# A change to a kernel

A Trainium2 kernel in raw Bass. Each change is traced through the code before it is run; then its result is given, and at the end why.

## The kernel

This version passes the check below. Parts that the changes do not touch are left out, as marked.

~~~python
from contextlib import ExitStack
import numpy as np
import concourse.bass as bass
from concourse import mybir
F32 = mybir.dt.float32
BF16 = mybir.dt.bfloat16
I32 = mybir.dt.int32
ALU = mybir.AluOpType
ACT = mybir.ActivationFunctionType
AX = mybir.AxisListType.X
P = 128
NB, T, D = 8, 256, 128
NTOK = NB * T
NT = NTOK // P
EPS = 1e-5
NE, F, CAP = 16, 512, 128
NF = F // P
GROW = D + NE
AROW = 132
ROWS = 96
MASKED = -1e30
RING = 4
TWO_ONES = float(np.array([0x3F803F80], np.uint32).view(np.float32)[0])
NPAIRS = 15
WRING = 4
XRING = 4
K_PART = (0, 0, 0, 1, 1, 2)
Q_PART = (0, 1, 2, 0, 1, 0)
class Layer:
# ... lines 30 to 39 left out
        def put(slot, *step):
            misc.setdefault(slot, []).append(step)
# ... lines 42 to 69 left out
    def slots(self):
        for t in range(self.first, self.last + 1):
            s = t if 0 <= t < NB * self.U else None
            m = t - self.shift
            m = m if 0 <= m < NB * self.U else None
            g = t - self.shift - 2
            g = g // self.GU - 1 if g >= self.GU and g % self.GU == 0 and g // self.GU <= NB * self.NG else None
            yield s, m, g, self.misc.get(t, [])
L0, L1 = Layer("l0", 16, True), Layer("l1", 8, False)
WEIGHTS = {}
def lay_columns():
    at = 0
    for name, width in (
        ("wq", D), ("wq_swap", D), ("wk", D), ("wk_swap", D), ("wv", D), ("rope", 2 * T),
        ("ident", P), ("wo", D), ("cw1", D), ("cw2", D // 2), ("cw3", D // 4), ("cw4", P), ("twist", D),
        ("gw1", D // 2), ("gw2", D // 4), ("gw3", P), ("bv", D),
        ("nw", D), ("rb", NE), ("rw", NE), ("fb1", NE * NF), ("cols", 16), ("iota", P), ("emask", NE),
        ("kval", 2), ("bits", 1 + NPAIRS),
    ):
        WEIGHTS[name] = (at, at + width)
        at += width
    return at
NW = lay_columns()
NW_FIRST = WEIGHTS["wo"][1]
COLS = {n: i for i, n in enumerate(("cb1", "cb2", "cb3", "cb4", "gb1", "gb2", "gb3", "range", "bq", "bk", "slot"))}
NCB = 128 + 512 + 512 + 128 + 128
def build_program(nc, xT_in, xtok_in, w_in, lowrank_in, cb_in, bits_in, ew_in, out):
    ctx = ExitStack()
    with ctx:
        def sb(name, shape, dt=F32):
            return ctx.enter_context(nc.sbuf_tensor(name, shape, dt))
        def sem(name):
            return ctx.enter_context(nc.semaphore(name))
        bank = [ctx.enter_context(nc.psum_tensor(f"bank{i}", [P, 512], F32)) for i in range(8)]
        score_bank, turned_bank, value_bank, misc_bank = bank[0:2], bank[2:4], bank[4:6], bank[6:8]
        parts_dram = {L.name: nc.dram_tensor(f"parts_{L.name}", [NB, 3, 2, P, T], BF16, kind="Internal").ap() for L in (L0, L1)}
        maxes_dram = {L.name: nc.dram_tensor(f"maxes_{L.name}", [NB, 2, L.H, T], BF16, kind="Internal").ap() for L in (L0, L1)}
        rows_dram = nc.dram_tensor("rows", [NTOK, GROW], F32, kind="Internal").ap()
        acc_dram = [nc.dram_tensor(f"acc{i}", [NTOK, AROW], F32, kind="Internal").ap() for i in range(2)]
# ... lines 109 to 114 left out
        x1T = sb("x1T", [P, NTOK])
        xf = xT0
        x2 = sb("x2", [P, NT, D])
        lowrank = x2[:].rearrange("p t c -> p (t c)")[:, 0:12 * D]
        x2T = x1T
# ... lines 120 to 130 left out
        shared = qst_all[:].rearrange("p r h i t -> p (r h i t)").bitcast(F32)
# ... lines 132 to 136 left out
        probsT = sb("probsT", [P, 8, 512])
# ... lines 138 to 142 left out
        stats = sb("stats", [P, 2, 4, 6])
        mv = sb("mv", [P, 2, 4, 2])
# ... lines 145 to 148 left out
        def qk_of(L, b):
            return qk[:, b % 2]
        def W(name):
            a, b = WEIGHTS[name]
            return w[:, a:b]
        def col(name, rows=P):
            a = WEIGHTS["cols"][0] + COLS[name]
            return w[0:rows, a:a + 1]
        ident = W("ident")
        identb, maskq, maskk = cb[:, 0:128], cb[:, 128:640], cb[:, 640:1152]
        same_expert, earlier = cb[:, 1152:1280], cb[:, 1280:1408]
        s_first, s_late, s_init_pool, s_init_dve, s_zero = sem("s_first"), sem("s_late"), sem("s_init_pool"), sem("s_init_dve"), sem("s_zero")
        S = {}
# ... lines 162 to 166 left out
                S[L.name, "stacked", r] = sem(f"stacked{r}_{L.name}")
                S[L.name, "maxrows", r] = sem(f"maxrows{r}_{L.name}")
        dve_self, act_self, pool_self = sem("dve_self"), sem("act_self"), sem("pool_self")
        f_z, f_act, f_T, f_x, f_gf, f_gact, f_coef, f_r, f_stats, f_rstd, f_norm, f_tr, f_ev = (sem("f_" + n) for n in (
            "z", "act", "T", "x", "gf", "gact", "coef", "r", "stats", "rstd", "norm", "tr", "ev"))
        c_w, c_ev, f_pad = sem("c_w"), sem("c_ev"), sem("f_pad")
        NCHUNK, CH = 4, 512
        hid1 = shared[:, 0:NCHUNK * CH].rearrange("p (c t) -> p c t", c=NCHUNK)
        hid2 = probsT[:, 0:NCHUNK, :]
        tanh = shared[:, NCHUNK * CH:2 * NCHUNK * CH].rearrange("p (c t) -> p c t", c=NCHUNK)
        gsum = sb("gsum", [P, NB])
        gh1, gh2, gt = sb("gh1", [P, NB]), sb("gh2", [P, NB]), sb("gt", [P, NB])
        halfb = sb("halfb", [P, 2])
        coefA, coefB = sb("coefA", [P, NB]), sb("coefB", [P, 2])
        m_ms, m_rr, m_xn, m_tr, m_ev, m_log, m_L, m_z, m_exp, m_probs, m_rows, m_LT, m_cnt, m_tot, m_base, m_tot2, m_base2, m_oh, m_pos, m_idx = (
            sem("m_" + n) for n in ("ms", "rr", "xn", "tr", "ev", "log", "L", "z", "exp", "probs", "rows", "LT", "cnt",
                                    "tot", "base", "tot2", "base2", "oh", "pos", "idx"))
        m_count = sem("m_count")
# ... lines 185 to 195 left out
        LT = sb("LT", [P, 2, P])
# ... lines 197 to 220 left out
        def _(sp):
# ... lines 222 to 238 left out
            def unstacked(L, b):
                sp.wait_ge(S[L.name, "split"], b + 1)
                if b >= 1:
                    sp.wait_ge(S[L.name, "written"], 16 * b)
                sp.dma_start(parts_dram[L.name][b].rearrange("a s f t -> f (a s) t"),
                             parts[:, b % 2].rearrange("p a s t -> p (a s) t")).then_inc(S[L.name, "written"], 16)
# ... lines 245 to 258 left out
            def max_rows(L, b):
                r = b % RING
                sp.wait_ge(S[L.name, "misc_read"], L.number["max", b] + 1)
                sp.dma_start(maxes_dram[L.name][b].rearrange("a h t -> h a t"), maxT[0:L.H, r])\
                  .then_inc(S[L.name, "maxwritten"], 16)
                sp.wait_ge(S[L.name, "maxwritten"], 16 * (b + 1))
                for h in range(L.halves):
                    sp.dma_start(qst[r][h][ROWS:ROWS + 2, :, :], maxes_dram[L.name][b, :, 8 * h:8 * h + 8, :])\
                      .then_inc(S[L.name, "maxrows", r], 16)
# ... lines 268 to 293 left out
        def _(pe):
            mm = nc.tensor.matmul
            tr = nc.tensor.transpose
            def attention(L, xT, wq, wk, wv):
                U, sems = L.U, lambda n: S[L.name, n]
                def misc(step):
                    n = L.number[step]
                    if n >= 2:
                        pe.wait_ge(sems("misc_read"), n - 1)
                    return misc_bank[n % 2]
# ... lines 304 to 326 left out
                def turned_unit(m):
# ... lines 328 to 335 left out
                    K = ROWS + 2
# ... lines 337 to 417 left out
            def compose():
                pe.wait_ge(s_late, 64)
                for i in range(3):
                    for c in range(2):
                        at = (2 * i + c) * 2 * D
                        v_f, u_f = lowrank[:, at:at + D], lowrank[:, at + D:at + 2 * D]
                        x = mm(value_bank[0][:, i * D:i * D + D], v_f, u_f, start=(c == 0), stop=(c == 1))
                x.then_inc(c_w, 1)
            pe.wait_ge(s_first, 48)
            pe.wait_ge(s_init_pool, 1)
            pe.wait_ge(s_init_dve, 1)
            attention(L0, xT0, (W("wq"), W("wq_swap")), (W("wk"), W("wk_swap")), W("wv"))
            pe.wait_ge(S["l0", "misc_read"], L0.nmisc)
            pe.wait_ge(S["l0", "exped"], NB * L0.U)
            pe.wait_ge(S["l0", "maxed"], NB * L0.U)
            pe.wait_ge(S["l0", "copied"], NB * L0.NG)
            n = 0
            for cyc in range(3):
                for layer in range(4):
                    for c in range(NCHUNK):
                        sl = slice(c * CH, c * CH + CH)
                        if n >= 4:
                            pe.wait_ge(f_act, n - 3)
                        o = bank[n % 4]
                        if layer == 0:
                            if cyc > 0:
                                pe.wait_ge(f_x, NCHUNK * (cyc - 1) + c + 1)
                            else:
                                pe.wait_ge(f_pad, 1)
                            x = mm(o[:], W("cw1"), (x1T if cyc == 0 else xf)[:, sl], start=True, stop=True)
                        else:
                            pe.wait_ge(f_act, n - 3)
                            src = (hid1, hid2, hid2)[layer - 1]
                            if layer == 1:
                                x = mm(o[0:64, :], W("cw2"), src[:, c, :], start=True, stop=True)
                            elif layer == 2:
                                x = mm(o[64:96, :], W("cw3"), src[:, c, :], start=True, stop=True)
                            else:
                                x = mm(o[:], W("cw4"), src[:, c, :], start=True, stop=True)
                        x.then_inc(f_z, 1)
                        n += 1
                    if layer == 0:
                        for c in range(NCHUNK):
                            if cyc > 0:
                                pe.wait_ge(f_x, NCHUNK * (cyc - 1) + c + 1)
                            mm(bank[4 + c][:], W("twist"), (x1T if cyc == 0 else xf)[:, c * CH:c * CH + CH],
                               start=True, stop=True).then_inc(f_T, 1)
                if cyc == 0:
                    pe.wait_ge(f_act, n)
                    for i, (wn, src, m_) in enumerate((("gw1", gsum, 64), ("gw2", gh1, 32), ("gw3", gh2, 128))):
                        pe.wait_ge(f_gf, 1) if i == 0 else pe.wait_ge(f_gact, i)
                        mm(bank[0][0:m_, 0:NB], W(wn), src[:], start=True, stop=True).then_inc(f_r, 1)
                    pe.wait_ge(f_gact, 3)
            for c in range(NCHUNK):
                pe.wait_ge(f_x, NCHUNK * 3 + c + 1)
                for i in range(4):
                    x = tr(bank[c][:, i * P:i * P + P], xf[:, c * CH + i * P:c * CH + i * P + P], ident)
                x.then_inc(f_tr, 1)
            for c in range(NCHUNK):
                pe.wait_ge(f_norm, c + 1)
                for i in range(4):
                    x = tr(bank[4 + c][:, i * P:i * P + P], x2[:, 4 * c + i, :], ident)
                x.then_inc(f_tr, 1)
            pe.wait_ge(f_ev, 4)
            attention(L1, x2T, (lr[:, 0, :], lr[:, 1, :]), None, lr[:, 2, :])
            pe.wait_ge(S["l1", "misc_read"], L1.nmisc)
            pe.wait_ge(S["l1", "exped"], NB * L1.U)
            pe.wait_ge(S["l1", "maxed"], NB * L1.U)
            pe.wait_ge(S["l1", "copied"], NB * L1.NG)
            for c in range(4):
                pe.wait_ge(m_xn, 4 * c + 4)
# ... lines 489 to 501 left out
            for i in range(2):
                pe.wait_ge(m_cnt, i + 1)
                mm(bank[6][:, 0:1], same_expert, cnt[:, 0:1], start=True, stop=True).then_inc(m_count, 1)
            with pe.Fori(0, NPAIRS) as i:
                pe.wait_ge(m_cnt, i + 3)
                mm(bank[6][:, 0:3], same_expert, cnt[:], start=True, stop=True).then_inc(m_count, 1)
            pe.wait_ge(m_tot, 1)
            mm(bank[7][:, 2:4], earlier, tot[:], start=True, stop=False, skip_group_check=True)
            mm(bank[7][:, 3:4], same_expert, tot[:, 0:1], start=False, stop=True, skip_group_check=True)
            mm(bank[7][:, 0:1], same_expert, gcount[:], start=True, stop=True, skip_group_check=True).then_inc(m_base, 1)
            pe.wait_ge(m_tot2, 1)
            mm(bank[7][:, 2:4], earlier, tot2[:], start=True, stop=False, skip_group_check=True)
            mm(bank[7][:, 3:4], same_expert, tot2[:, 0:1], start=False, stop=True, skip_group_check=True).then_inc(m_base2, 1)
            for e in range(NE):
                pe.wait_ge(m_oh, e + 1)
# ... lines 517 to 523 left out
            def turn_tokens(e):
                pe.wait_ge(e_g[e % XRING], 16 * (e // XRING + 1))
                if e >= 2:
                    pe.wait_ge(e_xtc, e - 1)
                tr(bank[e % 2][:, 0:P], xe[e % XRING][:, 0:D], ident).then_inc(e_xt, 1)
            turn_tokens(0)
            for e in range(NE):
# ... lines 531 to 549 left out
        def _(dve):
            v = nc.vector
            steps_done = [0]
            def settle(ins):
                ins.then_inc(dve_self, 1)
                steps_done[0] += 1
                dve.wait_ge(dve_self, steps_done[0])
            def attention(L):
                U, sems = L.U, lambda n: S[L.name, n]
                def own_max(n):
# ... lines 560 to 568 left out
                    else:
                        dst, src = nm[:, 1, 4 * g + 2 * k - 2:4 * g + 2 * k], o.rearrange("p (h k) -> p h k", k=T)
                    v.tensor_reduce(dst, src, AX, ALU.max, negate=True).then_inc(sems("maxed"), 1)
                def ready(step):
                    n = L.number[step]
                    dve.wait_ge(sems("misc_ready"), n + 1)
                    return misc_bank[n % 2]
                def read(ins):
                    ins.then_inc(sems("misc_read"), 1)
                def step(kind, b):
# ... lines 579 to 589 left out
                    if kind in ("q", "k"):
                        if L.causal:
                            if b >= 2:
                                dve.wait_ge(sems("split"), b - 1)
                            read(v.tensor_tensor(rot[:, b % 2, "qk".index(kind)], o2,
                                                 W("rope").rearrange("p (i c) -> p i c", i=2), ALU.mult))
                        else:
                            if b >= 1:
                                dve.wait_ge(sems("split"), b)
                            v.tensor_scalar(qk[:, b % 2, 0, :], o2[:, 0], col("bq"), None, ALU.add)
                            read(v.tensor_scalar(qk[:, b % 2, 1, :], o2[:, 1], col("bk"), None, ALU.add))
# ... lines 601 to 630 left out
                    elif kind == "proj_in":
                        read(v.tensor_copy(headsF[:, b % 2, :], o[:, 0:T]))
                    elif kind == "add":
                        read(v.tensor_tensor(res[:, b % 2], o[:, 0:T].rearrange("p (i c) -> p i c", i=2), x0[:, 2 * b:2 * b + 2, :], ALU.add))
                        dve.wait_ge(sems("misc_read"), L.number[kind, b] + 1)
                        norm_stats(b)
                    elif kind == "turn":
                        read(v.tensor_copy(x1T[:, b * T:b * T + T], o[:, 0:T]))
                def norm_stats(b):
                    for i in range(2):
                        x = v.bn_stats(stats[:, b % 2, i, :], res[:, b % 2, i, :])
                    settle(x)
                    for i in range(2):
                        x = v.bn_aggr(mv[:, b % 2, i, :], stats[:, b % 2, i, :])
                    x.then_inc(sems("stats"), 1)
                for s, m, g, steps in L.slots():
                    if L is L0 and s == L.U:
# ... lines 648 to 663 left out
            v.memset(mhalf[:], -0.5).then_inc(s_init_dve, 1)
            dve.wait_ge(s_first, 48)
            dve.wait_ge(s_init_pool, 1)
            dve.wait_ge(s_init_dve, 1)
            attention(L0)
            dve.wait_ge(S["l0", "misc_read"], L0.nmisc)
            v.tensor_reduce(gsum[:], x1T[:].rearrange("p (b t) -> p b t", t=T), AX, ALU.add).then_inc(f_gf, 1)
            dve.wait_ge(f_gf, 1)
            dve.wait_ge(f_gact, 3)
            v.tensor_scalar(coefA[:], gt[:], coefB[:, 1:2], 0.1, ALU.mult, ALU.add).then_inc(f_coef, 1)
            dve.wait_ge(f_coef, 1)
            for cyc in range(3):
                for c in range(NCHUNK):
                    sl = slice(c * CH, c * CH + CH)
                    dve.wait_ge(f_act, 16 * cyc + 13 + c)
                    for i in range(2):
                        x = v.tensor_scalar(tanh[:, c, i * T:i * T + T], tanh[:, c, i * T:i * T + T], coefB[:, 0:1],
                                            coefA[:, 2 * c + i:2 * c + i + 1], ALU.mult, ALU.add)
                    settle(x)
                    dve.wait_ge(f_T, NCHUNK * cyc + c + 1)
                    settle(v.tensor_tensor(tanh[:, c, :], bank[4 + c][:], tanh[:, c, :], ALU.mult))
                    x = v.tensor_tensor(xf[:, sl], (x1T if cyc == 0 else xf)[:, sl], tanh[:, c, :], ALU.add)
                    x.then_inc(f_x, 1)
            for c in range(NCHUNK):
                sl = slice(c * CH, c * CH + CH)
                dve.wait_ge(f_x, 8 + c + 1)
                v.tensor_tensor(xf[:, sl], xf[:, sl], x1T[:, sl], ALU.add).then_inc(f_x, 1)
            for c in range(NCHUNK):
                dve.wait_ge(f_tr, c + 1)
                if c >= 2:
                    dve.wait_ge(f_rstd, c - 1)
                for i in range(4):
                    x = v.bn_stats(stats[:, c % 2, i, :], bank[c][:, i * P:i * P + P])
                settle(x)
                for i in range(4):
                    x = v.bn_aggr(mv[:, c % 2, i, :], stats[:, c % 2, i, :])
                x.then_inc(f_stats, 1)
                dve.wait_ge(f_rstd, c + 1)
                for i in range(4):
                    x = v.tensor_scalar(x2[:, 4 * c + i, :], bank[c][:, i * P:i * P + P], mv[:, c % 2, i, 0:1],
                                        rstd[:, c % 2, i:i + 1], ALU.subtract, ALU.mult)
                x.then_inc(f_norm, 1)
            dve.wait_ge(f_norm, 4)
            for r in range(RING):
                x = v.memset(vst["l1"][r][:, :, :, L1.DH:L1.DH + 1], 1.0)
            settle(x)
            attention(L1)
            dve.wait_ge(S["l1", "normed"], NB)
            for t in range(NT):
                x = v.tensor_tensor_reduce(shared[:, t * D:t * D + D], x3[:, t, :], x3[:, t, :], 1.0, 0.0, ALU.mult, ALU.add, ms[:, t:t + 1])
            x.then_inc(m_ms, 1)
            dve.wait_ge(m_rr, 1)
            for t in range(NT):
                v.scalar_tensor_tensor(out=rows[:, t, 0:D], in0=x3[:, t, :], scalar=rr[:, t:t + 1], in1=W("nw"),
                                       op0=ALU.mult, op1=ALU.mult).then_inc(m_xn, 1)
            dve.wait_ge(m_log, 1)
            v.tensor_tensor(logit[:], bank[4][:, 0:NT * NE].rearrange("p (t e) -> p t e", e=NE),
# ... lines 721 to 726 left out
            settle(v.reciprocal(lrec[:], lsum[:]))
            v.tensor_tensor(rows[:, :, D:GROW], lz[:], lrec[:].unsqueeze(2).to_broadcast([P, NT, NE]), ALU.mult).then_inc(m_probs, 1)
            dve.wait_ge(m_LT, 1)
            settle(v.tensor_copy(LT[:].rearrange("p h j -> p (h j)"), bank[5][:, 0:2 * P]))
# ... lines 731 to 740 left out
            with dve.Fori(0, NPAIRS) as i:
# ... lines 742 to 747 left out
                dve.wait_ge(dve_self, i * 4 + (done + 2))
                v.tensor_scalar(inc[:], nhits[:], W("bits")[:, bass.ds(i + 1, 1)], None, ALU.mult).then_inc(dve_self, 1)
                dve.wait_ge(dve_self, i * 4 + (done + 3))
                v.scalar_tensor_tensor(out=cand[:], in0=bits[:, bass.ds(i * 3 + 4, 3)], scalar=inc[:], in1=found[:].to_broadcast([P, 3]),
# ... lines 752 to 788 left out
            for e in range(NE):
                v.tensor_scalar(ohe[:, e], oh[:], W("emask")[:, e:e + 1], None, ALU.mult).then_inc(m_oh, 1)
            for q in range(4):
                dve.wait_ge(m_pos, q + 1)
                x = v.tensor_scalar(le[:, 4 * q:4 * q + 4, :], bank[q][:].rearrange("p (e j) -> p e j", j=P), col("slot"), None, ALU.is_le)
            settle(x)
            settle(v.tensor_reduce(cntj[:], le, AX, ALU.add))
            v.scalar_tensor_tensor(out=idx[:], in0=bank[4][:, 0:NE], scalar=float(P), in1=cntj[:], op0=ALU.mult, op1=ALU.add).then_inc(m_idx, 1)
            for i in range(2):
                v.memset(yg[i][:, D:AROW], 0.0)
            def weigh(e):
                dve.wait_ge(e_y, e + 1)
                if e >= 2:
                    dve.wait_ge(e_add[e % 2], 16 * (e // 2))
                gate = xe[e % XRING][:, D + e:D + e + 1]
                v.tensor_copy(yg[e % 2][:, D:D + 1], gate)
                v.tensor_scalar(yg[e % 2][:, 0:D], bank[4 + e % 2][:, 0:D], gate, None, ALU.mult).then_inc(e_yg, 1)
            for e in range(NE + 1):
                if e < NE:
# ... lines 808 to 829 left out
            for t in range(NT):
                v.tensor_scalar(x0[:, t, :], acc[1][:, t, 0:D], fmv[:, t, 0:1], frstd[:, t:t + 1], ALU.subtract, ALU.mult).then_inc(d_norm, 1)
        @block.scalar
        def _(act):
            a = nc.scalar
            own = [0]
            def settle(ins):
                ins.then_inc(act_self, 1)
                own[0] += 1
                act.wait_ge(act_self, own[0])
            def attention(L):
                sems = lambda n: S[L.name, n]
                for s, m, g, steps in L.slots():
                    if m is not None:
                        act.wait_ge(sems("turned"), m + 1)
                        if m >= L.ring:
                            act.wait_ge(sems("pv"), (m - L.ring) // L.GU + 1)
                        a.activation(probsT[:, m % L.ring, :], turned_bank[m % 2][:], ACT.Exp, scale=float(L.DH) ** -0.5)\
                         .then_inc(sems("exped"), 1)
                    if g is not None:
                        b = g // L.NG
                        act.wait_ge(sems("pv"), g + 1)
                        if b >= 2:
                            act.wait_ge(sems("misc_read"), L.number["heads1" if L.causal else "heads0", b - 2] + 1)
                        a.copy(headsT[:, b % 2, g % L.NG, :], value_bank[g % 2][:, 0:T]).then_inc(sems("copied"), 1)
                    for kind, b in steps:
                        if kind == "split":
                            if L.causal:
                                act.wait_ge(sems("added"), b + 1)
                            else:
                                act.wait_ge(sems("misc_read"), L.number["q", b] + 1)
                            if b >= 2:
                                act.wait_ge(sems("written"), 16 * (b - 1))
                            a.copy(parts[:, b % 2, 0], qk_of(L, b)).then_inc(sems("kept"), 1)
                            act.wait_ge(sems("rest"), b + 1)
                            a.copy(parts[:, b % 2, 1], left[:, b % 2]).then_inc(sems("kept"), 1)
            attention(L0)
            act.wait_ge(s_late, 64)
            act.wait_ge(S["l0", "misc_read"], L0.nmisc)
            n = 0
            for cyc in range(3):
                for layer in range(4):
                    for c in range(NCHUNK):
                        act.wait_ge(f_z, n + 1)
                        o = bank[n % 4]
                        if layer == 0:
                            a.activation(hid1[:, c, :], o[:], ACT.Gelu, bias=col("cb1")).then_inc(f_act, 1)
                        elif layer == 1:
                            if cyc == 0 and c == 0:
                                act.wait_ge(f_pad, 1)
                            a.activation(hid2[0:64, c, :], o[0:64, :], ACT.Gelu, bias=col("cb2", 64)).then_inc(f_act, 1)
                        elif layer == 2:
                            a.activation(hid2[64:96, c, :], o[64:96, :], ACT.Gelu, bias=col("cb3")[64:96]).then_inc(f_act, 1)
                        else:
                            if cyc > 0:
                                act.wait_ge(f_x, NCHUNK * (cyc - 1) + c + 1)
                            a.activation(tanh[:, c, :], o[:], ACT.Tanh, bias=halfb[:, 0:1], scale=0.5).then_inc(f_act, 1)
                        n += 1
                if cyc == 0:
                    for i, (dst, m_, f, bname, sc) in enumerate((
                            (gh1, 64, ACT.Gelu, "gb1", 1.0 / T), (gh2, 32, ACT.Gelu, "gb2", 1.0), (gt, 128, ACT.Tanh, None, 0.5))):
                        act.wait_ge(f_r, i + 1)
                        a.activation(dst[0:m_, :], bank[0][0:m_, 0:NB], f, bias=halfb[:, 1:2] if bname is None else col(bname, m_),
                                     scale=sc).then_inc(f_gact, 1)
            for c in range(NCHUNK):
                act.wait_ge(f_tr, NCHUNK + c + 1)
                a.copy(x2T[:, c * CH:c * CH + CH], bank[4 + c][:]).then_inc(f_ev, 1)
            attention(L1)
            for c in range(4):
                act.wait_ge(m_tr, c + 1)
                a.copy(x2T[:, c * CH:c * CH + CH], bank[c][:]).then_inc(m_ev, 1)
            act.wait_ge(m_z, 1)
            a.activation(lz[:], lz[:], ACT.Exp).then_inc(m_exp, 1)
            for e in range(NE):
                act.wait_ge(e_h, e + 1)
                if e >= 2:
                    act.wait_ge(e_y, e - 1)
                for f in range(NF):
                    i = WEIGHTS["fb1"][0] + e * NF + f
# ... lines 909 to 911 left out
        def _(pool):
            gp = nc.gpsimd
            own = [0]
            def settle(ins):
                ins.then_inc(pool_self, 1)
                own[0] += 1
                pool.wait_ge(pool_self, own[0])
            def attention(L):
                sems = lambda n: S[L.name, n]
                for _, _, _, steps in L.slots():
                    for kind, b in steps:
                        if kind == "split":
                            if L.causal:
                                pool.wait_ge(sems("misc_read"), L.number["k", b] + 1)
                                gp.tensor_tensor(qk_of(L, b), rot[:, b % 2, :, 0, :], rot[:, b % 2, :, 1, :], ALU.add)\
                                  .then_inc(sems("added"), 1)
                            pool.wait_ge(sems("kept"), 2 * b + 1)
                            gp.tensor_tensor(left[:, b % 2], qk_of(L, b), parts[:, b % 2, 0], ALU.subtract).then_inc(sems("rest"), 1)
                            pool.wait_ge(sems("kept"), 2 * b + 2)
                            gp.tensor_tensor(parts[:, b % 2, 2], left[:, b % 2], parts[:, b % 2, 1], ALU.subtract).then_inc(sems("split"), 1)
                        if kind == "norm":
                            rsqrt(b, sems("stats"), sems("rstd"), 2)
            def rsqrt(b, ready, done, n):
                pool.wait_ge(ready, b + 1)
                settle(gp.tensor_scalar(vpe[:, b % 2, 0:n], mv[:, b % 2, 0:n, 1], EPS, None, ALU.add))
                gp.tensor_tensor(rstd[:, b % 2, 0:n], vpe[:, b % 2, 0:n], mhalf[:, 0:n], ALU.pow).then_inc(done, 1)
            settle(gp.memset(kst_all[ROWS:ROWS + 2].rearrange("p r i t -> p (r i t)").bitcast(F32), TWO_ONES))
            settle(gp.memset(ones_t[:], 1.0))
            settle(gp.memset(vst_all[:], 0.0))
            gp.memset(vst_all[:, :, :, :, L0.DH:L0.DH + 1], 1.0).then_inc(s_init_pool, 1)
            pool.wait_ge(s_init_dve, 1)
            attention(L0)
            pool.wait_ge(S["l0", "pv"], NB * L0.NG)
            pool.wait_ge(S["l0", "rstd"], NB)
            gp.memset(hid2[64:P], 0.0).then_inc(f_pad, 1)
            for c in range(NCHUNK):
                rsqrt(c, f_stats, f_rstd, 4)
            attention(L1)
            pool.wait_ge(m_ms, 1)
            settle(gp.tensor_scalar(rr[:], ms[:], 1.0 / D, EPS, ALU.mult, ALU.add))
            gp.tensor_tensor(rr[:], rr[:], mhalf[:], ALU.pow).then_inc(m_rr, 1)
            pool.wait_ge(m_idx, 1)
            pool.wait_ge(m_rows, 16)
            pool.wait_ge(s_zero, 16 * 16)
            def gather(e):
                gp.indirect_dma_start(out=xe[e % XRING][:], out_offset=None, in_=rows_dram,
                                      in_offset=bass.IndirectOffsetOnAxis(ap=idx[:, e:e + 1], axis=0)).then_inc(e_g[e % XRING], 16)
# ... lines 959 to 969 left out
            settle(gp.tensor_scalar(frstd[:], fmv[:, :, 1], EPS, None, ALU.add))
            gp.tensor_tensor(frstd[:], frstd[:], mhalf[:], ALU.pow).then_inc(d_rstd, 1)
    return nc
def kernel(**inputs):
# ... lines 974 to 978 left out
    X = x["L0_attn_X"].reshape(NTOK, D)
    wt = np.zeros((P, NW), f32)
    def put(name, a):
        s = WEIGHTS[name][0]
        wt[:a.shape[0], s:s + a.shape[1]] = a
# ... lines 984 to 992 left out
    angles = np.arange(T, dtype=f32)[None, :] * theta[:, None]
    feat = rows0 % dh
    put("rope", np.concatenate([np.cos(angles)[feat // 2], np.sin(angles)[feat // 2] * np.where(feat % 2, 1, -1)[:, None]], 1).astype(f32))
    put("ident", np.eye(P, dtype=f32))
    put("cw1", x["L0_ffn_cn_w1"])
    put("cw2", x["L0_ffn_cn_w2"])
    put("cw3", x["L0_ffn_cn_w3"])
    cw4 = np.zeros((P, P), f32)
    cw4[64:96] = x["L0_ffn_cn_w4"]
    put("cw4", cw4)
    tw = np.zeros((D, D), f32)
    for blk, (src, sign) in enumerate(((2, 1), (3, -1), (0, -1), (1, 1))):
        for i in range(32):
            tw[src * 32 + i, blk * 32 + i] = sign
    put("twist", tw)
    put("gw1", x["L0_ffn_gc_w1"])
    put("gw2", x["L0_ffn_gc_w2"])
    put("gw3", np.broadcast_to(x["L0_ffn_gc_w3"], (D // 4, P)))
    H, DH, R = L1.H, L1.DH, 32
    lowrank = np.zeros((P, 3, 2, 2, D), f32)
    for i, n in enumerate("qkv"):
        U, V = x["L1_attn_U" + n], x["L1_attn_V" + n]
# ... lines 1015 to 1021 left out
    put("bv", np.broadcast_to(x["L1_attn_bv"].reshape(1, D), (P, D)))
    put("nw", np.broadcast_to(x["L1_ffn_norm_weight"][None], (P, D)))
    put("rb", np.broadcast_to(x["L1_ffn_router_bias"][None], (P, NE)))
    put("rw", x["L1_ffn_router_weight"].T)
    put("fb1", x["L1_ffn_fc1_bias"].reshape(NE, NF, P).transpose(2, 0, 1).reshape(P, -1))
    cols = np.zeros((P, 16), f32)
    for n, a in (("cb1", x["L0_ffn_cn_b1"]), ("cb2", x["L0_ffn_cn_b2"]), ("cb3", x["L0_ffn_cn_b3"]),
                 ("cb4", np.broadcast_to(x["L0_ffn_cn_b4"], (P,))), ("gb1", x["L0_ffn_gc_b1"]), ("gb2", x["L0_ffn_gc_b2"]),
                 ("gb3", np.broadcast_to(x["L0_ffn_gc_b3"], (P,))), ("range", np.broadcast_to(x["L0_ffn_adaptive_range"], (P,))),
                 ("bq", x["L1_attn_bq"].T.reshape(-1)), ("bk", x["L1_attn_bk"].T.reshape(-1)), ("slot", np.arange(P, dtype=f32))):
        cols[:a.shape[0], COLS[n]] = a
    cols[:, COLS["cb3"]] = 0
    cols[64:96, COLS["cb3"]] = x["L0_ffn_cn_b3"]
    put("cols", cols)
    put("iota", np.broadcast_to(np.arange(P, dtype=f32)[None], (P, P)))
    part = np.arange(P)
    put("emask", (part[:, None] % NE == np.arange(NE)[None]).astype(f32))
    put("kval", np.stack([part // NE, part // NE + 8], 1).astype(f32))
    low = np.arange(2 * NPAIRS - 2, -1, -2)
# ... lines 1041 to 1044 left out
    maskq = np.tile(np.where(k > q, MASKED, 0.0), (1, 4))
    maskk = np.tile(np.where(q > k, MASKED, 0.0), (1, 4))
    same = (q % NE == k % NE)
    earlier = same & (q // NE < k // NE)
# ... lines 1049 to 1058 left out
    args = [nc.dram_tensor(n, a.shape, mybir.dt.from_np(a.dtype), kind="ExternalInput").ap() for n, a in arrays.items()]
    out = nc.dram_tensor("out_0", (NTOK, D), F32, kind="ExternalOutput").ap()
# ... lines 1061 to 1064 left out
~~~

## The check

Each version is built for the chip and then run in the instruction-level simulator with its race detector on. The run must end, and the outputs must be finite and agree with the reference within bounds. A version can fail by a data race, a semaphore race, a deadlock, NaN or inf, wrong values, a read of memory that it has not written, or a refusal by the build. The simulator fills memory that was never written with NaN and refuses most reads of bytes that still belong to an earlier tile.

## Change 1, to the kernel above

~~~diff
--- before.py
+++ after.py
@@ -76,12 +76,26 @@
             g = g // self.GU - 1 if g >= self.GU and g % self.GU == 0 and g // self.GU <= NB * self.NG else None
             yield s, m, g, self.misc.get(t, [])
 L0, L1 = Layer("l0", 16, True), Layer("l1", 8, False)
+NCHUNK, CH = 4, 512
+CYCLES = 3
+def network_steps():
+    steps = []
+    for cyc in range(CYCLES):
+        names = ["z1 0", "z1 1", "z1 2", "z1 3", "g 0", "z2 0", "twist 0", "z2 1", "twist 1", "z3 0", "g 1", "twist 2",
+                 "z3 1", "g 2", "z4 0", "z4 1", "twist 3", "z4 2", "z4 3"]
+        for name in names:
+            kind, i = name.split()
+            if kind != "g" or cyc == 0:
+                steps.append((kind, cyc, int(i)))
+    return steps
+NETWORK = network_steps()
+Z_NUMBER = {st: n for n, st in enumerate(st for st in NETWORK if st[0][0] == "z")}
 WEIGHTS = {}
 def lay_columns():
     at = 0
     for name, width in (
         ("wq", D), ("wq_swap", D), ("wk", D), ("wk_swap", D), ("wv", D), ("rope", 2 * T),
-        ("ident", P), ("wo", D), ("cw1", D), ("cw2", D // 2), ("cw3", D // 4), ("cw4", P), ("twist", D),
+        ("ident", P), ("wo", D), ("cw1", D), ("cw2", D // 2), ("cw3", D // 2), ("cw4", 2 * P), ("twist", D),
         ("gw1", D // 2), ("gw2", D // 4), ("gw3", P), ("bv", D),
         ("nw", D), ("rb", NE), ("rw", NE), ("fb1", NE * NF), ("cols", 16), ("iota", P), ("emask", NE),
         ("kval", 2), ("bits", 1 + NPAIRS),
@@ -170,10 +184,8 @@
         f_z, f_act, f_T, f_x, f_gf, f_gact, f_coef, f_r, f_stats, f_rstd, f_norm, f_tr, f_ev = (sem("f_" + n) for n in (
             "z", "act", "T", "x", "gf", "gact", "coef", "r", "stats", "rstd", "norm", "tr", "ev"))
         c_w, c_ev, f_pad = sem("c_w"), sem("c_ev"), sem("f_pad")
-        NCHUNK, CH = 4, 512
-        hid1 = shared[:, 0:NCHUNK * CH].rearrange("p (c t) -> p c t", c=NCHUNK)
-        hid2 = probsT[:, 0:NCHUNK, :]
-        tanh = shared[:, NCHUNK * CH:2 * NCHUNK * CH].rearrange("p (c t) -> p c t", c=NCHUNK)
+        hid1, tanh, moved, hid2, hid3 = (shared[:, at * CH:(at + n) * CH].rearrange("p (c t) -> p c t", t=CH)
+                                         for at, n in ((0, 4), (4, 4), (8, 4), (12, 2), (14, 2)))
         gsum = sb("gsum", [P, NB])
         gh1, gh2, gt = sb("gh1", [P, NB]), sb("gh2", [P, NB]), sb("gt", [P, NB])
         halfb = sb("halfb", [P, 2])
@@ -431,52 +443,50 @@
             pe.wait_ge(S["l0", "exped"], NB * L0.U)
             pe.wait_ge(S["l0", "maxed"], NB * L0.U)
             pe.wait_ge(S["l0", "copied"], NB * L0.NG)
-            n = 0
-            for cyc in range(3):
-                for layer in range(4):
-                    for c in range(NCHUNK):
-                        sl = slice(c * CH, c * CH + CH)
-                        if n >= 4:
-                            pe.wait_ge(f_act, n - 3)
-                        o = bank[n % 4]
-                        if layer == 0:
-                            if cyc > 0:
-                                pe.wait_ge(f_x, NCHUNK * (cyc - 1) + c + 1)
-                            else:
-                                pe.wait_ge(f_pad, 1)
-                            x = mm(o[:], W("cw1"), (x1T if cyc == 0 else xf)[:, sl], start=True, stop=True)
-                        else:
-                            pe.wait_ge(f_act, n - 3)
-                            src = (hid1, hid2, hid2)[layer - 1]
-                            if layer == 1:
-                                x = mm(o[0:64, :], W("cw2"), src[:, c, :], start=True, stop=True)
-                            elif layer == 2:
-                                x = mm(o[64:96, :], W("cw3"), src[:, c, :], start=True, stop=True)
-                            else:
-                                x = mm(o[:], W("cw4"), src[:, c, :], start=True, stop=True)
-                        x.then_inc(f_z, 1)
-                        n += 1
-                    if layer == 0:
-                        for c in range(NCHUNK):
-                            if cyc > 0:
-                                pe.wait_ge(f_x, NCHUNK * (cyc - 1) + c + 1)
-                            mm(bank[4 + c][:], W("twist"), (x1T if cyc == 0 else xf)[:, c * CH:c * CH + CH],
-                               start=True, stop=True).then_inc(f_T, 1)
-                if cyc == 0:
-                    pe.wait_ge(f_act, n)
-                    for i, (wn, src, m_) in enumerate((("gw1", gsum, 64), ("gw2", gh1, 32), ("gw3", gh2, 128))):
-                        pe.wait_ge(f_gf, 1) if i == 0 else pe.wait_ge(f_gact, i)
-                        mm(bank[0][0:m_, 0:NB], W(wn), src[:], start=True, stop=True).then_inc(f_r, 1)
-                    pe.wait_ge(f_gact, 3)
+            pe.wait_ge(f_pad, 1)
+            for kind, cyc, i in NETWORK:
+                x_now = x1T if cyc == 0 else xf
+                if kind in ("z1", "twist") and cyc > 0:
+                    pe.wait_ge(f_x, NCHUNK * (cyc - 1) + i + 1)
+                if kind == "twist":
+                    if cyc == 0 and i == 3:
+                        pe.wait_ge(f_gact, 3)
+                    mm(bank[4 + i][:], W("twist"), x_now[:, i * CH:i * CH + CH], start=True, stop=True).then_inc(f_T, 1)
+                elif kind == "g":
+                    name, src, rows_ = (("gw1", gsum, 64), ("gw2", gh1, 32), ("gw3", gh2, P))[i]
+                    if i == 0:
+                        pe.wait_ge(f_gf, NB)
+                    else:
+                        pe.wait_ge(f_gact, i)
+                    mm(bank[7][0:rows_, 0:NB], W(name), src[:], start=True, stop=True).then_inc(f_r, 1)
+                else:
+                    n = Z_NUMBER[kind, cyc, i]
+                    o = bank[n % 4]
+                    if n >= 4:
+                        pe.wait_ge(f_act, n - 3)
+                    if kind == "z1":
+                        x = mm(o[:], W("cw1"), x_now[:, i * CH:i * CH + CH], start=True, stop=True)
+                    elif kind == "z2":
+                        pe.wait_ge(f_act, Z_NUMBER["z1", cyc, 2 * i + 1] + 1)
+                        for j in range(2):
+                            x = mm(o[64 * j:64 * j + 64, :], W("cw2"), hid1[:, 2 * i + j, :], start=True, stop=True)
+                    elif kind == "z3":
+                        pe.wait_ge(f_act, Z_NUMBER["z2", cyc, i] + 1)
+                        x = mm(o[0:64, :], W("cw3"), hid2[:, i, :], start=True, stop=True)
+                    else:
+                        pe.wait_ge(f_act, Z_NUMBER["z3", cyc, i // 2] + 1)
+                        x = mm(o[:], W("cw4")[:, i % 2 * P:i % 2 * P + P], hid3[:, i // 2, :], start=True, stop=True)
+                    x.then_inc(f_z, 1)
             for c in range(NCHUNK):
-                pe.wait_ge(f_x, NCHUNK * 3 + c + 1)
+                pe.wait_ge(f_x, NCHUNK * (CYCLES - 1) + c + 1)
                 for i in range(4):
-                    x = tr(bank[c][:, i * P:i * P + P], xf[:, c * CH + i * P:c * CH + i * P + P], ident)
+                    x = tr(bank[4 + c][:, i * P:i * P + P], xf[:, c * CH + i * P:c * CH + i * P + P], ident)
                 x.then_inc(f_tr, 1)
+            pe.wait_ge(f_act, len(Z_NUMBER))
             for c in range(NCHUNK):
                 pe.wait_ge(f_norm, c + 1)
                 for i in range(4):
-                    x = tr(bank[4 + c][:, i * P:i * P + P], x2[:, 4 * c + i, :], ident)
+                    x = tr(bank[c][:, i * P:i * P + P], x2[:, 4 * c + i, :], ident)
                 x.then_inc(f_tr, 1)
             pe.wait_ge(f_ev, 4)
             attention(L1, x2T, (lr[:, 0, :], lr[:, 1, :]), None, lr[:, 2, :])
@@ -636,6 +646,7 @@
                         norm_stats(b)
                     elif kind == "turn":
                         read(v.tensor_copy(x1T[:, b * T:b * T + T], o[:, 0:T]))
+                        v.tensor_reduce(gsum[:, b:b + 1], o[:, 0:T], AX, ALU.add).then_inc(f_gf, 1)
                 def norm_stats(b):
                     for i in range(2):
                         x = v.bn_stats(stats[:, b % 2, i, :], res[:, b % 2, i, :])
@@ -667,40 +678,40 @@
             dve.wait_ge(s_init_dve, 1)
             attention(L0)
             dve.wait_ge(S["l0", "misc_read"], L0.nmisc)
-            v.tensor_reduce(gsum[:], x1T[:].rearrange("p (b t) -> p b t", t=T), AX, ALU.add).then_inc(f_gf, 1)
-            dve.wait_ge(f_gf, 1)
             dve.wait_ge(f_gact, 3)
             v.tensor_scalar(coefA[:], gt[:], coefB[:, 1:2], 0.1, ALU.mult, ALU.add).then_inc(f_coef, 1)
             dve.wait_ge(f_coef, 1)
-            for cyc in range(3):
+            for cyc in range(CYCLES):
+                x_now = x1T if cyc == 0 else xf
+                for c in range(NCHUNK):
+                    dve.wait_ge(f_T, NCHUNK * cyc + c + 1)
+                    for i in range(2):
+                        half = slice(i * T, i * T + T)
+                        x = v.scalar_tensor_tensor(out=moved[:, c, half], in0=bank[4 + c][:, half], scalar=coefA[:, 2 * c + i:2 * c + i + 1],
+                                                   in1=x_now[:, c * CH + i * T:c * CH + i * T + T], op0=ALU.mult, op1=ALU.add)
+                    if cyc == CYCLES - 1:
+                        settle(x)
+                        x = v.tensor_tensor(moved[:, c, :], moved[:, c, :], x1T[:, c * CH:c * CH + CH], ALU.add)
+                settle(x)
                 for c in range(NCHUNK):
                     sl = slice(c * CH, c * CH + CH)
-                    dve.wait_ge(f_act, 16 * cyc + 13 + c)
-                    for i in range(2):
-                        x = v.tensor_scalar(tanh[:, c, i * T:i * T + T], tanh[:, c, i * T:i * T + T], coefB[:, 0:1],
-                                            coefA[:, 2 * c + i:2 * c + i + 1], ALU.mult, ALU.add)
-                    settle(x)
-                    dve.wait_ge(f_T, NCHUNK * cyc + c + 1)
-                    settle(v.tensor_tensor(tanh[:, c, :], bank[4 + c][:], tanh[:, c, :], ALU.mult))
-                    x = v.tensor_tensor(xf[:, sl], (x1T if cyc == 0 else xf)[:, sl], tanh[:, c, :], ALU.add)
-                    x.then_inc(f_x, 1)
-            for c in range(NCHUNK):
-                sl = slice(c * CH, c * CH + CH)
-                dve.wait_ge(f_x, 8 + c + 1)
-                v.tensor_tensor(xf[:, sl], xf[:, sl], x1T[:, sl], ALU.add).then_inc(f_x, 1)
+                    dve.wait_ge(f_act, Z_NUMBER["z4", cyc, c] + 1)
+                    settle(v.scalar_tensor_tensor(out=tanh[:, c, :], in0=tanh[:, c, :], scalar=coefB[:, 0:1], in1=bank[4 + c][:],
+                                                  op0=ALU.mult, op1=ALU.mult))
+                    v.tensor_tensor(xf[:, sl], moved[:, c, :], tanh[:, c, :], ALU.add).then_inc(f_x, 1)
             for c in range(NCHUNK):
                 dve.wait_ge(f_tr, c + 1)
                 if c >= 2:
                     dve.wait_ge(f_rstd, c - 1)
                 for i in range(4):
-                    x = v.bn_stats(stats[:, c % 2, i, :], bank[c][:, i * P:i * P + P])
+                    x = v.bn_stats(stats[:, c % 2, i, :], bank[4 + c][:, i * P:i * P + P])
                 settle(x)
                 for i in range(4):
                     x = v.bn_aggr(mv[:, c % 2, i, :], stats[:, c % 2, i, :])
                 x.then_inc(f_stats, 1)
                 dve.wait_ge(f_rstd, c + 1)
                 for i in range(4):
-                    x = v.tensor_scalar(x2[:, 4 * c + i, :], bank[c][:, i * P:i * P + P], mv[:, c % 2, i, 0:1],
+                    x = v.tensor_scalar(x2[:, 4 * c + i, :], bank[4 + c][:, i * P:i * P + P], mv[:, c % 2, i, 0:1],
                                         rstd[:, c % 2, i:i + 1], ALU.subtract, ALU.mult)
                 x.then_inc(f_norm, 1)
             dve.wait_ge(f_norm, 4)
@@ -866,34 +877,29 @@
             attention(L0)
             act.wait_ge(s_late, 64)
             act.wait_ge(S["l0", "misc_read"], L0.nmisc)
-            n = 0
-            for cyc in range(3):
-                for layer in range(4):
-                    for c in range(NCHUNK):
-                        act.wait_ge(f_z, n + 1)
-                        o = bank[n % 4]
-                        if layer == 0:
-                            a.activation(hid1[:, c, :], o[:], ACT.Gelu, bias=col("cb1")).then_inc(f_act, 1)
-                        elif layer == 1:
-                            if cyc == 0 and c == 0:
-                                act.wait_ge(f_pad, 1)
-                            a.activation(hid2[0:64, c, :], o[0:64, :], ACT.Gelu, bias=col("cb2", 64)).then_inc(f_act, 1)
-                        elif layer == 2:
-                            a.activation(hid2[64:96, c, :], o[64:96, :], ACT.Gelu, bias=col("cb3")[64:96]).then_inc(f_act, 1)
-                        else:
-                            if cyc > 0:
-                                act.wait_ge(f_x, NCHUNK * (cyc - 1) + c + 1)
-                            a.activation(tanh[:, c, :], o[:], ACT.Tanh, bias=halfb[:, 0:1], scale=0.5).then_inc(f_act, 1)
-                        n += 1
-                if cyc == 0:
-                    for i, (dst, m_, f, bname, sc) in enumerate((
-                            (gh1, 64, ACT.Gelu, "gb1", 1.0 / T), (gh2, 32, ACT.Gelu, "gb2", 1.0), (gt, 128, ACT.Tanh, None, 0.5))):
-                        act.wait_ge(f_r, i + 1)
-                        a.activation(dst[0:m_, :], bank[0][0:m_, 0:NB], f, bias=halfb[:, 1:2] if bname is None else col(bname, m_),
-                                     scale=sc).then_inc(f_gact, 1)
+            act.wait_ge(f_pad, 1)
+            for kind, cyc, i in NETWORK:
+                if kind == "g":
+                    dst, rows_, func, bias, scale = ((gh1, 64, ACT.Gelu, col("gb1", 64), 1.0 / T), (gh2, 32, ACT.Gelu, col("gb2", 32), 1.0),
+                                                     (gt, P, ACT.Tanh, halfb[:, 1:2], 0.5))[i]
+                    act.wait_ge(f_r, i + 1)
+                    a.activation(dst[0:rows_, :], bank[7][0:rows_, 0:NB], func, bias=bias, scale=scale).then_inc(f_gact, 1)
+                elif kind != "twist":
+                    n = Z_NUMBER[kind, cyc, i]
+                    o = bank[n % 4]
+                    act.wait_ge(f_z, n + 1)
+                    if kind == "z1":
+                        x = a.activation(hid1[:, i, :], o[:], ACT.Gelu, bias=col("cb1"))
+                    elif kind == "z2":
+                        x = a.activation(hid2[:, i, :], o[:], ACT.Gelu, bias=col("cb2"))
+                    elif kind == "z3":
+                        x = a.activation(hid3[0:64, i, :], o[0:64, :], ACT.Gelu, bias=col("cb3", 64))
+                    else:
+                        x = a.activation(tanh[:, i, :], o[:], ACT.Tanh, bias=halfb[:, 0:1], scale=0.5)
+                    x.then_inc(f_act, 1)
             for c in range(NCHUNK):
                 act.wait_ge(f_tr, NCHUNK + c + 1)
-                a.copy(x2T[:, c * CH:c * CH + CH], bank[4 + c][:]).then_inc(f_ev, 1)
+                a.copy(x2T[:, c * CH:c * CH + CH], bank[c][:]).then_inc(f_ev, 1)
             attention(L1)
             for c in range(4):
                 act.wait_ge(m_tr, c + 1)
@@ -943,7 +949,7 @@
             attention(L0)
             pool.wait_ge(S["l0", "pv"], NB * L0.NG)
             pool.wait_ge(S["l0", "rstd"], NB)
-            gp.memset(hid2[64:P], 0.0).then_inc(f_pad, 1)
+            gp.memset(hid3[64:P], 0.0).then_inc(f_pad, 1)
             for c in range(NCHUNK):
                 rsqrt(c, f_stats, f_rstd, 4)
             attention(L1)
@@ -996,9 +1002,11 @@
     put("ident", np.eye(P, dtype=f32))
     put("cw1", x["L0_ffn_cn_w1"])
     put("cw2", x["L0_ffn_cn_w2"])
-    put("cw3", x["L0_ffn_cn_w3"])
-    cw4 = np.zeros((P, P), f32)
-    cw4[64:96] = x["L0_ffn_cn_w4"]
+    cw3, cw4 = np.zeros((P, D // 2), f32), np.zeros((P, 2 * P), f32)
+    for j in range(2):
+        cw3[64 * j:64 * j + 64, 32 * j:32 * j + 32] = x["L0_ffn_cn_w3"]
+        cw4[32 * j:32 * j + 32, P * j:P * j + P] = x["L0_ffn_cn_w4"]
+    put("cw3", cw3)
     put("cw4", cw4)
     tw = np.zeros((D, D), f32)
     for blk, (src, sign) in enumerate(((2, 1), (3, -1), (0, -1), (1, 1))):
@@ -1025,13 +1033,11 @@
     put("rw", x["L1_ffn_router_weight"].T)
     put("fb1", x["L1_ffn_fc1_bias"].reshape(NE, NF, P).transpose(2, 0, 1).reshape(P, -1))
     cols = np.zeros((P, 16), f32)
-    for n, a in (("cb1", x["L0_ffn_cn_b1"]), ("cb2", x["L0_ffn_cn_b2"]), ("cb3", x["L0_ffn_cn_b3"]),
+    for n, a in (("cb1", x["L0_ffn_cn_b1"]), ("cb2", np.tile(x["L0_ffn_cn_b2"], 2)), ("cb3", np.tile(x["L0_ffn_cn_b3"], 2)),
                  ("cb4", np.broadcast_to(x["L0_ffn_cn_b4"], (P,))), ("gb1", x["L0_ffn_gc_b1"]), ("gb2", x["L0_ffn_gc_b2"]),
                  ("gb3", np.broadcast_to(x["L0_ffn_gc_b3"], (P,))), ("range", np.broadcast_to(x["L0_ffn_adaptive_range"], (P,))),
                  ("bq", x["L1_attn_bq"].T.reshape(-1)), ("bk", x["L1_attn_bk"].T.reshape(-1)), ("slot", np.arange(P, dtype=f32))):
         cols[:a.shape[0], COLS[n]] = a
-    cols[:, COLS["cb3"]] = 0
-    cols[64:96, COLS["cb3"]] = x["L0_ffn_cn_b3"]
     put("cols", cols)
     put("iota", np.broadcast_to(np.arange(P, dtype=f32)[None], (P, P)))
     part = np.arange(P)
~~~

### Trace

1. The diff, hunk by hunk.
- Module level: `NETWORK`, `Z_NUMBER` and `CYCLES` are new; `cw3` widens from 32 to 64 and `cw4` from 128 to 256.
- Buffers: `hid1, tanh, moved, hid2, hid3` all lie in `shared`; `hid2` leaves `probsT`.
- PE: one loop over `NETWORK`. z goes to banks 0-3, twist to 4-7, g to bank 7; the final transposes swap halves.
- DVE attention: a `tensor_reduce` into `gsum` after the turn copy, incrementing `f_gf`.
- DVE network: `moved` is precomputed, and the residual joins it in the last cycle.
- ACT: the same `NETWORK` order; copies read `bank[c]`.
- Pool: the memset moves to `hid3[64:P]`.
- Host: block `cw3`, split `cw4`, tiled `cb2` and `cb3`.

2. Space in `shared`. The views end at 16*512 = 8192 floats. `qst[r][h][ROWS:ROWS+2, :, :]` receives 8 heads by T=256, with RING 4 and 16/8 = 2 halves: 4*2*8*256 = 16384 bf16, which is 8192 floats. The allocation line is left out, but these shapes give an exact fit. `w` grows by 32+128 floats, 640 bytes a partition. `NW_FIRST` ends at `wo`, ahead of the widened columns.

3. Numbering. Each cycle has 12 z steps: z1 0-3 are n=0..3, z2 are 4,5, z3 are 6,7, z4 are 8..11. The last is 35. Banks are n%4. At n=4, `pe.wait_ge(f_act, n - 3)` asks for 1, so z1 0 has left bank 0. At n=12 it asks for 9, so z4 0 has been read. At n=35 it asks for 32, so n=31 is read. ACT walks the same list and is strict FIFO, so the counts name the right steps.

4. Dependences inside a cycle.
- z2 0 waits f_act 2, z2 1 waits 4: both hid1 chunks exist.
- z3 0 waits 5, z3 1 waits 6.
- z4 0 waits 7, z4 2 waits 8.
- Cycle 1 adds 12 to each.

The two z2 matmuls write partitions 0-63 and 64-127 of one bank. The Trainium skill's PSUM page makes the zero region per bank and written quadrant, so the second `start=True` does not clear the first half. The increment is on the second, and matmuls complete in order.

5. Shapes and values. z3 contracts 128 rows of `hid2` with block-diagonal `cw3` into 64 rows. `hid3[0:64]` is written by ACT. Who writes rows 64-127? `gp.memset(hid3[64:P], 0.0).then_inc(f_pad, 1)`, and PE waits `f_pad` before the loop. z4 i picks rows 32*(i%2) through its `cw4` half, matching chunk 2*(i//2)+i%2. `cb2` tiles 64 to 128 and `cb3` tiles 32 to 64. No unwritten row enters a product here. `gh1` rows above 64 and `gh2` rows above 32 enter g1 and g2 exactly as before; their fill is not printed.

6. Does the Pool memset hit live qst data? It covers floats 7168-8191, in r=3, partitions 64-127, where batch 7's stack may sit. Pool waits `S["l0", "pv"], NB * L0.NG`. The last pv follows the score and turned matmuls on PE, which consumed that stack after its DMAs. That wait closes it. ACT writes to `hid1` come after `f_z`, hence after PE's drain waits.

7. Circular waits in cycle 0? PE issues z1 0-3, then g0 on `f_gf` 8, which needs only DVE attention. ACT does z1 0-3, g0, z2, z3 0, g1, z3 1, g2. PE g1 needs f_gact 1; g2 needs 2, after ACT's z3 0; twist 3 needs 3, after z3 1. DVE waits f_gact 3, then f_T 4, and twist 3 precedes z4 2 without needing DVE. In cycle 1, z1 0 needs f_x 1, which DVE gives after f_act 9 and f_T 4. Every edge points back.

8. PSUM banks 4-7. g and twist 3 share bank 7, and `pe.wait_ge(f_gact, 3)` separates them in cycle 0. Twist of cycle 1 into bank 4+i waits f_x i+1, which follows DVE's last read, the `in1=bank[4 + c][:]` product. The last transposes into 4+c wait f_x 9+c. The later ones into banks 0-3 wait f_act 36. L1 starts after f_norm 4 and f_ev 4, freeing both halves.

9. `tanh`: the old ACT wait on `f_x` is gone. In cycle 1, does z4 i overwrite a chunk that DVE still reads? PE's z1 0-3 of that cycle waited f_x 1..4, and ACT's z4 waits f_z behind them. The order is transitive.

10. `xf`: DVE writes chunk c after f_act of z4 c and f_T of all four twists, so z1 and twist readers are finished. `moved` reads of `xf` in cycle 1 follow f_T, itself behind f_x. `settle(x)` closes `moved` before its use; in cycle 2 it also sits before the in-place addition of x1T. The algebra is x + T*coefA + tanh*coefB*T, plus x1T at the end, as before. Each `scalar_tensor_tensor` has one PSUM tensor input, which the PSUM page allows.

11. The added reduce. `read(v.tensor_copy(x1T[...], o[:, 0:T]))` increments `misc_read`, and only then does `v.tensor_reduce(gsum[:, b:b+1], o[:, 0:T], ...)` read the same bank. Could PE's step k+2, waiting `misc_read` at k+1, write that bank during the reduce? The misc wait alone does not cover it. For the last turn, first writers of banks 6 and 7 come after g0's `pe.wait_ge(f_gf, NB)`: closed, provided turn 7 is last or followed by fewer than two steps.

12. Turns 0 to 6 depend on which steps follow and on PE's other waits on DVE. `maxed` from a later `own_max` would order the reduce before a later score unit, and 16 units a batch make such waits frequent; near the tail these thin out. The schedule in `__init__` and the waits of `score_unit` are left out, so this place stays open: a weakness, not a shown race.

13. Forecast: counts, banks, shapes and values of the network all close. The riskiest access is the late PSUM read by `tensor_reduce` after `misc_read`; its final instance is closed by `pe.wait_ge(f_gf, NB)`, the earlier ones only if unseen waits order them. A pass is more likely, with a data race there the main alternative.

Verdict before the run: it passes the check (chance of passing: 66 in 100).

### Result

The version failed with a data race.

~~~text
PsumBankConflict: PSUM bank conflict (core 0): PE WRITE(bank7) and the earlier DVE READ(bank7) both use PSUM bank 7, partitions 0-31, and nothing orders them: the earlier instruction is DVE instruction #231 and engine PE is only synchronized with DVE instructions through #230.
Prior Instruction I-3712 : DVE TensorReduce out=[dt.float32@gsum_set+5:[[8, 128], [1, 1]]] in=[dt.float32@bank7_set:[[512, 128], [1, 256]]] op=AluOpType.add axis=AxisListType.X  update:S[f_gf]++1
Current Instruction I-1845 :  PE Matmult wait:S[copied_l0]>=28 out=[dt.float32@bank7_set:[[512, 128], [1, 128]]] in=[dt.float32@w_set+1152:[[2802, 128], [1, 128]], dt.float32@headsT_set+128:[[2048, 128], [1, 128]]] start_tensor_calc=True stop_tensor_calc=True is_transpose=True tile_size=(128, 128) tile_position=(0, 0) 
~~~

## Trying a fix

Steps 11 and 12 left this place open. DVE #231 is the `gsum` reduce for batch 5, from bank 7; PE's transpose I-1845 is synchronized only through #230, the `x1T` copy carrying `misc_read`. The increment must follow both reads, so the copy goes last.

~~~diff
--- before.py
+++ after.py
@@ -646,6 +646,6 @@
                         norm_stats(b)
                     elif kind == "turn":
+                        v.tensor_reduce(gsum[:, b:b + 1], o[:, 0:T], AX, ALU.add).then_inc(f_gf, 1)
                         read(v.tensor_copy(x1T[:, b * T:b * T + T], o[:, 0:T]))
-                        v.tensor_reduce(gsum[:, b:b + 1], o[:, 0:T], AX, ALU.add).then_inc(f_gf, 1)
                 def norm_stats(b):
                     for i in range(2):
~~~

The release of the misc bank now sits on the second read, as in the noncausal `q`/`k` branch, where two `v.tensor_scalar` reads share one increment on the later one. No count changes: `f_gf` still reaches 8 and `misc_read` still follows the `x1T` write. No space or new wait is added. The remaining risk is a second fault in the rewritten network, such as an access in left-out lines, that this early stop hid; a pass is clearly likelier. Chance of passing: 85 in 100.

The patched version passed the check.

The run confirms that the new order closes the reported conflict, and the check found no second fault; the patched version was not run on a chip. The patch cures the fault: `misc_read` now follows both reads of the bank, and `gsum` is still summed inside attention. PE's reuse of the bank has to wait for the reduce; PE's reads of `x1T` behind the `misc_read` wait now follow it too, although they do not need it.

## Why change 1 failed

The deciding rule is in the message and on the Trainium skill's PSUM page: TensorE and VectorE may not touch one bank and quadrant at once. That page records `PSUM_COLLISION` and wrong data for colliding reads, so a chip is exposed whenever the two overlap; no run shows how often. By the message both also use columns 0-127 of the bank, so a reduce that reads them after the write sums the transpose's data instead. Before the change, `gsum` was reduced from `x1T` in SBUF after the wait for `L0.nmisc`, so the copy was the `turn` branch's one read of the bank and its increment was enough.

The trace in hindsight. Steps 11 and 12 reached the fault. Step 11 saw that "The misc wait alone does not cover it". Step 12 then called it "a weakness, not a shown race", left it open, and leaned without a quoted line on frequent waits through `maxed` on a later `own_max` to order the reduces of turns 0 to 6. Step 13 made a pass of that.

A `maxed` count orders the reduce only if it is raised after the reduce and awaited before the reuse; no printed line shows that, and the message disproves the cover for one of those turns.

Step 12's "16 units a batch" also has no printed support: 16 is an argument of `Layer`, and the value of `U` is not printed. The trace named no second fault, and the patched version showed none.

To carry over. When a second read of a buffer is added beside an existing one on the same in-order engine, check that the increment which frees the buffer sits on or after the last read; a cover by other waits counts only when an increment on or after the new read and a wait for it before the reuse can be quoted.
